# A change to a kernel

A Trainium2 kernel in raw Bass. Each change is traced through the code before it is run; then its result is given, and at the end why.

## The inputs

From the reference program:

~~~python
kernel_name = 'mk_flamingo_gated_d1_seqx_r4_bf30a1'
~~~

The reference program's inputs, by name, type and shape:

~~~text
x: float32 [16, 128, 256]
ctx_1024: float32 [16, 128, 256]
g_xattn: float32 [1]
g_ffn: float32 [1]
L0_xattn_W_reduce: float32 [256, 256]
L0_xattn_b_reduce: float32 [256]
L0_ffn_kernel: bfloat16 [256, 256]
L0_ffn_input_scale: float32 [1]
L0_ffn_kernel_scale: float32 [1]
L0_ffn_bias: bfloat16 [256]
~~~

## The kernel

This version passes the check below.

~~~python
from contextlib import ExitStack
import concourse.bass as bass
from concourse import mybir
F32 = mybir.dt.float32
BF16 = mybir.dt.bfloat16
FP8 = mybir.dt.float8e4
I32 = mybir.dt.int32
ALU = mybir.AluOpType
ACT = mybir.ActivationFunctionType
P = 128
WINDOW = 20
EPS = 1e-5
OUTSIDE = 1e30
ROUND_4_BITS = 1.5 * 2.0 ** 20
E4M3_LEAST_NORMAL = 2.0 ** -6
E4M3_LARGEST_FINITE = 3.4e38 / 464
CHIP_E4M3_LARGEST = 240.0
WARM_UP = 8
def flamingo_block(nc, x, x_t, ctx, ctx_t, w_t, small, ffn_consts, out):
    D = 256
    DC = D // P
    PAIR = 2 * D
    PAIRS = x.shape[1] // PAIR
    NB = 2
    LAST = PAIRS - 1
    assert x.shape[0] == P and PAIRS >= 8 and PAIRS % 2 == 0
    with ExitStack() as stack:
        def sb(name, shape, dt=F32):
            return stack.enter_context(nc.sbuf_tensor(name, shape, dt))
        def bank(name, shape, dt=F32):
            return stack.enter_context(nc.psum_tensor(name, shape, dt))
        def sem(name):
            return stack.enter_context(nc.semaphore(name))
        x_sb = sb("x_sb", [P, PAIRS * PAIR])
        ctx_sb = sb("ctx_sb", [P, PAIRS * PAIR])
        ctxt_sb = sb("ctxt_sb", [P, PAIRS * PAIR])
        xt_sb = sb("xt_sb", [P, 2, DC, NB, P])
        keys_sb = sb("keys_sb", [P, 2, DC, NB, P])
        neg_sb = sb("neg_sb", [P, 2, NB, P])
        probs_sb = sb("probs_sb", [P, 2, NB, P])
        probst_sb = sb("probst_sb", [P, 2, NB, P])
        normed_sb = sb("normed_sb", [P, 2, NB, DC, P], BF16)
        quant_sb = sb("quant_sb", [P, 2, NB, DC, P], FP8)
        scaled_sb = sb("scaled_sb", [P, NB, DC * P])
        wide_sb = sb("wide_sb", [P, 2, NB, DC, P], BF16)
        y_sb = sb("y_sb", [P, 2, NB, D], BF16)
        negmin_sb = sb("negmin_sb", [P, 2, NB])
        rowsum_sb = sb("rowsum_sb", [P, 2, NB])
        recip_sb = sb("recip_sb", [P, 2, NB])
        bn1_sb = sb("bn1_sb", [P, 2, NB, 6])
        mv1_sb = sb("mv1_sb", [P, 2, NB, 2])
        var1_sb = sb("var1_sb", [P, 2, NB])
        rstd1_sb = sb("rstd1_sb", [P, 2, NB])
        bn2_sb = sb("bn2_sb", [P, 2, NB, 6])
        mv2_sb = sb("mv2_sb", [P, 2, NB, 2])
        var2_sb = sb("var2_sb", [P, 2, NB])
        negmean2_sb = sb("negmean2_sb", [P, 2, NB])
        rstd2_sb = sb("rstd2_sb", [P, 2, NB])
        w_sb = sb("w_sb", [P, DC, D])
        wc_sb = sb("wc_sb", [P, DC, D])
        wstat_sb = sb("wstat_sb", [P, DC + 1, 6])
        wmean_sb = sb("wmean_sb", [P, DC + 1, 2])
        small_sb = sb("small_sb", [P, 4 + DC + D])
        scal_sb = small_sb[:, 0:4]
        bcol_sb = small_sb[:, 4:4 + DC]
        brow_sb = small_sb[:, 4 + DC:4 + DC + D]
        bc_sb = sb("bc_sb", [P, DC])
        ffnc_sb = sb("ffnc_sb", [P, (DC + NB) * D], BF16)
        wf_sb = ffnc_sb[:, 0:DC * D]
        bias_sb = ffnc_sb[:, DC * D:(DC + NB) * D].rearrange("p (b f) -> p b f", b=NB)
        wq_sb = sb("wq_sb", [P, DC, D], BF16)
        tanh_sb = sb("tanh_sb", [P, 2])
        inv_sb = sb("inv_sb", [P, 2])
        prod_sb = sb("prod_sb", [P, 1])
        half_sb = sb("half_sb", [P, NB])
        band_sb = sb("band_sb", [P, P])
        ident_sb = sb("ident_sb", [P, P])
        identb_sb = sb("identb_sb", [P, P], BF16)
        is_wide_sb = sb("is_wide_sb", [P, 1], I32)
        wscaled_sb = sb("wscaled_sb", [P, DC * D])
        magic_sb = sb("magic_sb", [P, DC * D])
        rounded_sb = sb("rounded_sb", [P, DC * D], BF16)
        spoil_sb = sb("spoil_sb", [P, DC * D], BF16)
        warm_sb = sb("warm_sb", [P, PAIR], BF16)
        keys_ps = bank("keys_ps", [P, DC, NB * P])
        scores_ps = [bank(f"scores_ps{h}", [P, 512]) for h in range(NB)]
        probst_ps = bank("probst_ps", [P, 4, P])
        attn_ps = [bank(f"attn_ps{h}", [P, 512]) for h in range(NB)]
        normedt_ps = bank("normedt_ps", [P, 2 * NB, DC, P], BF16)
        ffn_ps = bank("ffn_ps", [P, NB, D])
        def normedt_at(p, h):
            if p is LAST and h == 1:
                return scores_ps[1][:, 0:P].bitcast(BF16).rearrange("p (c r) -> p c r", c=DC)
            return normedt_ps[:, h]
        def keys_at(p, o):
            return ffn_ps[:, 0] if p is 0 and o == 1 else keys_ps[:, o, :]
        def ffn_at(p, h):
            return scores_ps[0][:, 0:D] if p is LAST and h == 1 else ffn_ps[:, h, :]
        x_landed = [sem("x_landed0"), sem("x_landed1")]
        xt_landed = [sem("xt_landed0"), sem("xt_landed1")]
        ctx_landed = [sem("ctx_landed0"), sem("ctx_landed1")]
        ctxt_landed = [sem("ctxt_landed0"), sem("ctxt_landed1")]
        w_landed = [sem("w_landed0"), sem("w_landed1")]
        small_landed = sem("small_landed")
        ffn_landed = sem("ffn_landed")
        stored = sem("stored")
        pool_step = sem("pool_step")
        consts_made = sem("consts_made")
        tanh_made = sem("tanh_made")
        scales_made = sem("scales_made")
        w_centred = sem("w_centred")
        b_centred = sem("b_centred")
        zeros_made = sem("zeros_made")
        wide_decided = sem("wide_decided")
        magic_made = sem("magic_made")
        weights_rounded = sem("weights_rounded")
        dve_step = sem("dve_step")
        wq_made = sem("wq_made")
        keys_done = sem("keys_done")
        keys_copied = sem("keys_copied")
        scores_done = sem("scores_done")
        masked = sem("masked")
        probs_done = sem("probs_done")
        probst_done = sem("probst_done")
        probst_copied = sem("probst_copied")
        attn_done = sem("attn_done")
        recip_done = sem("recip_done")
        resid_done = sem("resid_done")
        bn1_done = sem("bn1_done")
        stats1_done = sem("stats1_done")
        var1_done = sem("var1_done")
        rstd1_done = sem("rstd1_done")
        bn2_done = sem("bn2_done")
        stats2_done = sem("stats2_done")
        var2_done = sem("var2_done")
        rstd2_done = sem("rstd2_done")
        var2_last = sem("var2_last")
        normed = sem("normed")
        normedt_done = sem("normedt_done")
        quantized = sem("quantized")
        scaled_done = sem("scaled_done")
        ffn_done = sem("ffn_done")
        y_copied = sem("y_copied")
        y_biased = sem("y_biased")
        result_done = sem("result_done")
        block = stack.enter_context(nc.Block())
        def landed_count(p, parity):
            return (p - parity) * 8 + 16
        def run(engine, step, first, last, lo, hi):
            for i in range(first, lo):
                step(i, i % 2)
            for i in range(lo, hi, 2):
                step(i, lo % 2, full=True)
                step(i + 1, (lo + 1) % 2, full=True)
            for i in range(hi, last + 1):
                step(i, i % 2)
        def take_magic(link, u, magic):
            link(nc.vector.tensor_scalar(magic.bitcast(I32), u.bitcast(I32), 0x7F800000, None, ALU.bitwise_and))
            return nc.vector.tensor_scalar(magic, magic, E4M3_LEAST_NORMAL, ROUND_4_BITS, ALU.max, ALU.mult)
        def spoil_overflows(link, rounded, zeros_or_nan, out_e4m3):
            link(nc.vector.tensor_scalar(zeros_or_nan, rounded, E4M3_LARGEST_FINITE, 0.0, ALU.mult, ALU.mult))
            return nc.vector.tensor_tensor(out_e4m3, rounded, zeros_or_nan, ALU.add)
        def branch(engine, program):
            engine.wait_ge(wide_decided, 1)
            is_wide = engine.value_load(is_wide_sb[0:1, 0:1], min_val=0, max_val=1)
            with engine.If(is_wide == 0):
                program(False)
            with engine.Else():
                program(True)
        def cols(p, start, size):
            return bass.ds(p * PAIR + start, size)
        @block.sync
        def _(sp):
            def load(p, parity, first=False):
                for dst, src, landed in ((ctxt_sb, ctx_t, ctxt_landed), (x_sb, x, x_landed), (ctx_sb, ctx, ctx_landed)):
                    if not first:
                        sp.wait_ge(landed[parity], landed_count(p - 2, parity))
                    sp.dma_start(dst[:, cols(p, 0, PAIR)], src[:, cols(p, 0, PAIR)]).then_inc(landed[parity], 16)
                    if dst is ctxt_sb:
                        if not first:
                            sp.wait_ge(scores_done, (p - 2) * NB + NB)
                        sp.dma_start(xt_sb[:, parity].rearrange("p c b r -> p (c b r)"),
                                     x_t[:, cols(p, 0, PAIR)]).then_inc(xt_landed[parity], 16)
                        if first and p == 0:
                            sp.dma_start(ffnc_sb[:, :], ffn_consts).then_inc(ffn_landed, 16)
            def store(p):
                sp.wait_ge(result_done, p * NB + NB)
                sp.dma_start(out[:, cols(p, 0, PAIR)], x_sb[:, cols(p, 0, PAIR)]).then_inc(stored, 16)
            def store_last(h):
                sp.wait_ge(result_done, LAST * NB + h + 1)
                sp.dma_start(out[:, cols(LAST, h * D, D)], x_sb[:, cols(LAST, h * D, D)]).then_inc(stored, 16)
            def step(i, parity, full=False):
                if full or i + 2 < PAIRS:
                    load(i + 2, parity)
                if full or i >= 3:
                    store(i - 3)
            for c in range(DC):
                sp.dma_start(w_sb[:, c, :], w_t[:, c * D:(c + 1) * D]).then_inc(w_landed[c], 16)
            sp.dma_start(small_sb[:, :], small).then_inc(small_landed, 16)
            load(0, 0, first=True)
            load(1, 1, first=True)
            run(sp, step, 0, PAIRS + 1, 3, 5)
            for h in range(NB):
                store_last(h)
            sp.wait_ge(stored, 16 * (LAST + NB))
        @block.gpsimd
        def _(pool):
            made = [0]
            def link(ins):
                made[0] += 1
                ins.then_inc(pool_step, 1)
                pool.wait_ge(pool_step, made[0])
            link(nc.gpsimd.memset(ident_sb[:, :], 0.0))
            link(nc.gpsimd.affine_select(out=ident_sb[:, :], in_=ident_sb[:, :], compare_op=ALU.not_equal, fill=1.0,
                                         base=0, pattern=[[-1, P]], channel_multiplier=1))
            link(nc.gpsimd.memset(half_sb[:, :], -0.5))
            link(nc.gpsimd.memset(band_sb[:, :], 0.0))
            link(nc.gpsimd.affine_select(out=band_sb[:, :], in_=band_sb[:, :], compare_op=ALU.is_ge, fill=OUTSIDE,
                                         base=WINDOW, pattern=[[-1, P]], channel_multiplier=1))
            link(nc.gpsimd.affine_select(out=band_sb[:, :], in_=band_sb[:, :], compare_op=ALU.is_ge, fill=OUTSIDE,
                                         base=WINDOW, pattern=[[1, P]], channel_multiplier=-1))
            nc.gpsimd.tensor_copy(identb_sb[:, :], ident_sb[:, :]).then_inc(consts_made, 1)
            def rstd1(p, s):
                pool.wait_ge(stats1_done, p * NB + NB)
                nc.gpsimd.tensor_scalar(var1_sb[:, s, :], mv1_sb[:, s, :, 1], 1.0, EPS,
                                        ALU.mult, ALU.add).then_inc(var1_done, 1)
                pool.wait_ge(var1_done, p + 1)
                nc.gpsimd.tensor_tensor(rstd1_sb[:, s, :], var1_sb[:, s, :], half_sb[:, :],
                                        ALU.pow).then_inc(rstd1_done, 1)
            def norm2(p, s):
                pool.wait_ge(stats2_done, p * NB + NB)
                nc.gpsimd.tensor_scalar(var2_sb[:, s, :], mv2_sb[:, s, :, 1], 1.0, EPS,
                                        ALU.mult, ALU.add).then_inc(var2_done, 1)
                nc.gpsimd.tensor_scalar(negmean2_sb[:, s, :], mv2_sb[:, s, :, 0], -1.0, 0.0,
                                        ALU.mult, ALU.add).then_inc(var2_done, 1)
                pool.wait_ge(var2_done, p * 2 + 2)
                nc.gpsimd.tensor_tensor(rstd2_sb[:, s, :], var2_sb[:, s, :], half_sb[:, :],
                                        ALU.pow).then_inc(rstd2_done, 1)
                pool.wait_ge(rstd2_done, p + 1)
                for h in range(NB):
                    nc.gpsimd.tensor_scalar(normed_sb[:, s, h].rearrange("p c r -> p (c r)"), x_sb[:, cols(p, h * D, D)],
                                            negmean2_sb[:, s, h:h + 1], rstd2_sb[:, s, h:h + 1],
                                            ALU.add, ALU.mult).then_inc(normed, 1)
            def step(i, parity, full=False):
                if full or i + 1 < PAIRS:
                    rstd1(i + 1, 1 - parity)
                if full or i >= 1:
                    norm2(i - 1, 1 - parity)
            pool.wait_ge(small_landed, 16)
            nc.gpsimd.tensor_scalar(is_wide_sb[:, :], scal_sb[:, 2:3], scal_sb[:, 2:3], (CHIP_E4M3_LARGEST ** 2) ** -1 * D,
                                    ALU.mult, ALU.is_lt).then_inc(wide_decided, 1)
            def round_weights_end():
                pool.wait_ge(magic_made, 1)
                nc.gpsimd.tensor_tensor(wscaled_sb[:, :], wscaled_sb[:, :], magic_sb[:, :],
                                        ALU.add).then_inc(weights_rounded, 1)
                pool.wait_ge(weights_rounded, 1)
                nc.gpsimd.tensor_tensor(rounded_sb[:, :], wscaled_sb[:, :], magic_sb[:, :],
                                        ALU.subtract).then_inc(weights_rounded, 1)
            rstd1(0, 0)
            round_weights_end()
            run(pool, step, 0, LAST, 1, 7)
            for h in range(NB):
                pool.wait_ge(var2_last, h + 1)
                nc.gpsimd.tensor_tensor(rstd2_sb[:, LAST % 2, h:h + 1], var2_sb[:, LAST % 2, h:h + 1], half_sb[:, 0:1],
                                        ALU.pow).then_inc(rstd2_done, 1)
        @block.scalar
        def _(act):
            nc.scalar.preload_act_table(ACT.Exp)
            act.wait_ge(small_landed, 16)
            nc.scalar.activation(tanh_sb[:, :], scal_sb[:, 0:2], ACT.Tanh).then_inc(tanh_made, 1)
            def copy_keys(p, s):
                for c in range(DC):
                    act.wait_ge(keys_done, p + DC if p != 0 else c + 1)
                    ins = nc.scalar.activation(keys_sb[:, s, c].rearrange("p b k -> p (b k)"), keys_at(p, c),
                                               ACT.Identity, bias=bc_sb[:, c:c + 1])
                ins.then_inc(keys_copied, 1)
            def softmax(p, s):
                for h in range(NB):
                    act.wait_ge(masked, p * NB + h + 1)
                    nc.scalar.activation(probs_sb[:, s, h], neg_sb[:, s, h], ACT.Exp, bias=negmin_sb[:, s, h:h + 1],
                                         scale=-1.0, accum_out=rowsum_sb[:, s, h:h + 1]).then_inc(probs_done, 1)
            def copy_probst(p, s):
                act.wait_ge(probst_done, p + 1)
                if p is 0:
                    act.wait_ge(tanh_made, 1)
                nc.scalar.activation(probst_sb[:, s], probst_ps[:, 0:NB, :], ACT.Copy,
                                     scale=tanh_sb[:, 0:1]).then_inc(probst_copied, 1)
            def scale_wide(p, h):
                nc.scalar.activation(scaled_sb[:, h], normedt_at(p, h).rearrange("p c r -> p (c r)"), ACT.Copy,
                                     scale=inv_sb[:, 0:1]).then_inc(scaled_done, 1)
            def quantize(p, s, wide):
                act.wait_ge(normedt_done, p + 1)
                if p is 0:
                    act.wait_ge(scales_made, 2)
                if wide:
                    for h in range(NB):
                        scale_wide(p, h)
                    return
                nc.scalar.activation(quant_sb[:, s].rearrange("p b c r -> p (b c r)"),
                                     normedt_ps[:, 0:NB].rearrange("p b c r -> p (b c r)"), ACT.Copy,
                                     scale=inv_sb[:, 0:1], saturate=False).then_inc(quantized, 1)
            def copy_y(p, s):
                act.wait_ge(ffn_done, p + 1)
                if p >= 2:
                    act.wait_ge(result_done, (p - 1) * NB)
                nc.scalar.activation(y_sb[:, s], ffn_ps[:, :, :], ACT.Copy, scale=prod_sb[:, 0:1]).then_inc(y_copied, 1)
            def quantize_last(h, wide):
                act.wait_ge(normedt_done, LAST + h + 1)
                if wide:
                    scale_wide(LAST, h)
                    return
                nc.scalar.activation(quant_sb[:, LAST % 2, h], normedt_at(LAST, h), ACT.Copy,
                                     scale=inv_sb[:, 0:1], saturate=False).then_inc(quantized, 1)
            def copy_y_last(h):
                act.wait_ge(ffn_done, LAST + h + 1)
                act.wait_ge(result_done, (LAST - 1) * NB)
                nc.scalar.activation(y_sb[:, LAST % 2, h], ffn_at(LAST, h), ACT.Copy,
                                     scale=prod_sb[:, 0:1]).then_inc(y_copied, 1)
            def program(wide):
                def step(i, parity, full=False):
                    if full or i < PAIRS:
                        softmax(i, parity)
                    if full or i >= 2:
                        quantize(i - 2, parity, wide)
                    if full or i < PAIRS:
                        copy_probst(i, parity)
                    if full or i + 1 < PAIRS:
                        copy_keys(i + 1, 1 - parity)
                    if full or i >= 2:
                        copy_y(i - 2, parity)
                act.wait_ge(b_centred, 1)
                copy_keys(0, 0)
                run(act, step, 0, PAIRS, 2, 6)
                for h in range(NB):
                    quantize_last(h, wide)
                for h in range(NB):
                    copy_y_last(h)
            branch(act, program)
        @block.vector
        def _(dve):
            made = [0]
            def link(ins):
                made[0] += 1
                ins.then_inc(dve_step, 1)
                dve.wait_ge(dve_step, made[0])
            def centre_weights():
                for c in range(DC):
                    dve.wait_ge(w_landed[c], 16)
                    link(nc.vector.bn_stats(wstat_sb[:, c, :], w_sb[:, c, :]))
                    link(nc.vector.bn_aggr(wmean_sb[:, c, :], wstat_sb[:, c, :]))
                    nc.vector.tensor_scalar(wc_sb[:, c, :], w_sb[:, c, :], wmean_sb[:, c, 0:1], -1.0,
                                            ALU.subtract, ALU.mult).then_inc(w_centred, 1)
            def centre_bias():
                dve.wait_ge(small_landed, 16)
                link(nc.vector.bn_stats(wstat_sb[:, DC, :], brow_sb))
                link(nc.vector.bn_aggr(wmean_sb[:, DC, :], wstat_sb[:, DC, :]))
                nc.vector.tensor_scalar(bc_sb[:, :], bcol_sb, wmean_sb[:, DC, 0:1], -1.0,
                                        ALU.subtract, ALU.mult).then_inc(b_centred, 1)
            def scales():
                nc.vector.tensor_scalar(prod_sb[:, :], scal_sb[:, 2:3], scal_sb[:, 3:4], None,
                                        ALU.mult).then_inc(scales_made, 1)
                nc.vector.reciprocal(inv_sb[:, :], scal_sb[:, 2:4]).then_inc(scales_made, 1)
            def round_weights():
                dve.wait_ge(ffn_landed, 16)
                dve.wait_ge(scales_made, 2)
                link(nc.vector.tensor_scalar(wscaled_sb[:, :], wf_sb, inv_sb[:, 1:2], None, ALU.mult))
                take_magic(link, wscaled_sb[:, :], magic_sb[:, :]).then_inc(magic_made, 1)
            def finish_weights():
                dve.wait_ge(weights_rounded, 2)
                spoil_overflows(link, rounded_sb[:, :], spoil_sb[:, :],
                                wq_sb[:, :, :].rearrange("p c f -> p (c f)")).then_inc(wq_made, 1)
            def bn1(p, s, h):
                if h == 0:
                    dve.wait_ge(x_landed[s], landed_count(p, s))
                nc.vector.bn_stats(bn1_sb[:, s, h, :], x_sb[:, cols(p, h * D, D)]).then_inc(bn1_done, 1)
            def aggr1(p, s):
                dve.wait_ge(bn1_done, p * NB + NB)
                for h in range(NB):
                    nc.vector.bn_aggr(mv1_sb[:, s, h, :], bn1_sb[:, s, h, :]).then_inc(stats1_done, 1)
            def mask(p, s):
                dve.wait_ge(rstd1_done, p + 1)
                for h in range(NB):
                    dve.wait_ge(scores_done, p * NB + h + 1)
                    nc.vector.tensor_tensor_reduce(neg_sb[:, s, h], scores_ps[h][:, 0:P], band_sb[:, :],
                                                   rstd1_sb[:, s, h:h + 1], 3e38, ALU.add, ALU.min,
                                                   negmin_sb[:, s, h:h + 1]).then_inc(masked, 1)
            def residual(p, s):
                dve.wait_ge(recip_done, p + 1)
                for h in range(NB):
                    dve.wait_ge(attn_done, p * NB + h + 1)
                    xs = x_sb[:, cols(p, h * D, D)]
                    nc.vector.scalar_tensor_tensor(out=xs, in0=attn_ps[h][:, 0:D], scalar=recip_sb[:, s, h:h + 1], in1=xs,
                                                   op0=ALU.mult, op1=ALU.add).then_inc(resid_done, 1)
            def bn2(p, s, h):
                dve.wait_ge(resid_done, p * NB + h + 1)
                nc.vector.bn_stats(bn2_sb[:, s, h, :], x_sb[:, cols(p, h * D, D)]).then_inc(bn2_done, 1)
            def aggr2(p, s):
                dve.wait_ge(bn2_done, p * NB + NB)
                for h in range(NB):
                    nc.vector.bn_aggr(mv2_sb[:, s, h, :], bn2_sb[:, s, h, :]).then_inc(stats2_done, 1)
            def reciprocal(p, s):
                dve.wait_ge(probs_done, p * NB + NB)
                nc.vector.reciprocal(recip_sb[:, s, :], rowsum_sb[:, s, :]).then_inc(recip_done, 1)
            def add_bias(p, s):
                dve.wait_ge(y_copied, p + 1)
                nc.vector.tensor_tensor(y_sb[:, s], y_sb[:, s], bias_sb, ALU.add).then_inc(y_biased, 1)
            def result(p, s, h):
                dve.wait_ge(y_biased, p + 1 + (h if p is LAST else 0))
                xs = x_sb[:, cols(p, h * D, D)]
                nc.vector.scalar_tensor_tensor(out=xs, in0=y_sb[:, s, h], scalar=tanh_sb[:, 1:2], in1=xs,
                                               op0=ALU.mult, op1=ALU.add).then_inc(result_done, 1)
            def round_wide(p, s, h):
                dve.wait_ge(scaled_done, p * NB + h + 1)
                magic, rounded = magic_sb[:, 0:DC * P], rounded_sb[:, 0:DC * P]
                link(take_magic(link, scaled_sb[:, h], magic))
                link(nc.vector.tensor_tensor(scaled_sb[:, h], scaled_sb[:, h], magic, ALU.add))
                link(nc.vector.tensor_tensor(rounded, scaled_sb[:, h], magic, ALU.subtract))
                ins = spoil_overflows(link, rounded, spoil_sb[:, 0:DC * P],
                                      wide_sb[:, s, h].rearrange("p c r -> p (c r)"))
                if p is LAST or h == NB - 1:
                    ins.then_inc(quantized, 1)
            def variance_last(h):
                s = LAST % 2
                dve.wait_ge(bn2_done, LAST * NB + h + 1)
                nc.vector.bn_aggr(mv2_sb[:, s, h, :], bn2_sb[:, s, h, :]).then_inc(stats2_done, 1)
                dve.wait_ge(stats2_done, LAST * NB + h + 1)
                nc.vector.tensor_scalar(var2_sb[:, s, h:h + 1], mv2_sb[:, s, h, 1:2], EPS, None,
                                        ALU.add).then_inc(var2_last, 1)
            def norm_last(h):
                s = LAST % 2
                dve.wait_ge(rstd2_done, LAST + h + 1)
                nc.vector.tensor_scalar(normed_sb[:, s, h].rearrange("p c r -> p (c r)"), x_sb[:, cols(LAST, h * D, D)],
                                        mv2_sb[:, s, h, 0:1], rstd2_sb[:, s, h:h + 1],
                                        ALU.subtract, ALU.mult).then_inc(normed, 1)
            def finish_last(h):
                s = LAST % 2
                dve.wait_ge(y_copied, LAST + h + 1)
                nc.vector.tensor_tensor(y_sb[:, s, h], y_sb[:, s, h], bias_sb[:, h], ALU.add).then_inc(y_biased, 1)
                result(LAST, s, h)
            def program(wide):
                made[0] = steps_before
                def step(i, parity, full=False):
                    other = 1 - parity
                    if full or i >= 1:
                        residual(i - 1, other)
                    if full or i < PAIRS:
                        mask(i, parity)
                    if full or i + 1 < PAIRS:
                        bn1(i + 1, other, 0)
                        bn1(i + 1, other, 1)
                    if full or i >= 1:
                        bn2(i - 1, other, 0)
                    if full or i + 1 < PAIRS:
                        aggr1(i + 1, other)
                    if full or i >= 1:
                        bn2(i - 1, other, 1)
                    if full or i < PAIRS:
                        reciprocal(i, parity)
                    if full or i >= 1:
                        aggr2(i - 1, other)
                    if full or i >= 3:
                        add_bias(i - 3, other)
                    if full or i >= 3:
                        for h in range(NB):
                            result(i - 3, other, h)
                    if i is 0:
                        finish_weights()
                    if wide and i >= 2:
                        for h in range(NB):
                            round_wide(i - 2, parity, h)
                bn1(0, 0, 0)
                bn1(0, 0, 1)
                aggr1(0, 0)
                round_weights()
                dve.wait_ge(tanh_made, 1)
                dve.wait_ge(consts_made, 1)
                run(dve, step, 0, LAST, 3, 7)
                residual(LAST, LAST % 2)
                for h in range(NB):
                    bn2(LAST, LAST % 2, h)
                    variance_last(h)
                norm_last(0)
                add_bias(LAST - 2, LAST % 2)
                norm_last(1)
                for h in range(NB):
                    result(LAST - 2, LAST % 2, h)
                if wide:
                    for h in range(NB):
                        round_wide(LAST - 1, 1 - LAST % 2, h)
                add_bias(LAST - 1, 1 - LAST % 2)
                for h in range(NB):
                    result(LAST - 1, 1 - LAST % 2, h)
                for h in range(NB):
                    if wide:
                        round_wide(LAST, LAST % 2, h)
                    finish_last(h)
            nc.vector.memset(warm_sb[:, :].bitcast(F32), 0.0).then_inc(zeros_made, 1)
            centre_weights()
            centre_bias()
            scales()
            steps_before = made[0]
            branch(dve, program)
        @block.tensor
        def _(pe):
            def keys(p, s, o):
                if o == 0:
                    pe.wait_ge(ctxt_landed[s], landed_count(p, s))
                    if p is not 0:
                        pe.wait_ge(keys_copied, p)
                for c in range(DC):
                    if p is 0 and o == 0:
                        pe.wait_ge(w_centred, c + 1)
                    ins = nc.tensor.matmul(keys_at(p, o), wc_sb[:, c, o * P:(o + 1) * P],
                                           ctxt_sb[:, cols(p, c * NB * P, NB * P)],
                                           start=(c == 0), stop=(c == DC - 1))
                if o == DC - 1 or p is 0:
                    ins.then_inc(keys_done, 1)
            def scores(p, s):
                pe.wait_ge(xt_landed[s], landed_count(p, s))
                pe.wait_ge(keys_copied, p + 1)
                if p is not 0:
                    pe.wait_ge(masked, p * NB)
                for h in range(NB):
                    for c in range(DC):
                        ins = nc.tensor.matmul(scores_ps[h][:, 0:P], xt_sb[:, s, c, h, :], keys_sb[:, s, c, h, :],
                                               start=(c == 0), stop=(c == DC - 1))
                    ins.then_inc(scores_done, 1)
            def transpose_probs(p, s):
                pe.wait_ge(probs_done, p * NB + NB)
                if p is not 0:
                    pe.wait_ge(probst_copied, p)
                for h in range(NB):
                    ins = nc.tensor.transpose(probst_ps[:, h, :], probs_sb[:, s, h], ident_sb[:, :])
                ins.then_inc(probst_done, 1)
            def attend(p, s):
                pe.wait_ge(ctx_landed[s], landed_count(p, s))
                pe.wait_ge(probst_copied, p + 1)
                if p is not 0:
                    pe.wait_ge(resid_done, p * NB)
                for h in range(NB):
                    nc.tensor.matmul(attn_ps[h][:, 0:D], probst_sb[:, s, h], ctx_sb[:, cols(p, h * D, D)],
                                     start=True, stop=True).then_inc(attn_done, 1)
            def transpose_normed(p, s, batches):
                pe.wait_ge(normed, p * NB + batches[-1] + 1)
                if p is LAST and batches[0] == 1:
                    pe.wait_ge(masked, PAIRS * NB)
                elif p is not 0:
                    pe.wait_ge(quantized, p)
                for h in batches:
                    for c in range(DC):
                        ins = nc.tensor.transpose(normedt_at(p, h)[:, c, :], normed_sb[:, s, h, c, :], identb_sb[:, :])
                ins.then_inc(normedt_done, 1)
            def ffn(p, s, batches, wide):
                pe.wait_ge(quantized, p + 1 + (batches[0] if p is LAST else 0))
                if p is 0:
                    pe.wait_ge(wq_made, 1)
                elif p is LAST and batches[0] == 1:
                    pe.wait_ge(masked, PAIRS * NB)
                else:
                    pe.wait_ge(y_copied, p)
                for h in batches:
                    for c in range(DC):
                        ins = nc.tensor.matmul(ffn_at(p, h), (wide_sb if wide else quant_sb)[:, s, h, c, :], wq_sb[:, c, :],
                                               start=(c == 0), stop=(c == DC - 1))
                ins.then_inc(ffn_done, 1)
            def program(wide):
                def step(i, parity, full=False):
                    if full or i < PAIRS:
                        scores(i, parity)
                    if full or i + 1 < PAIRS:
                        keys(i + 1, 1 - parity, 0)
                    if full or i >= 2:
                        transpose_normed(i - 2, parity, range(NB))
                    if full or i < PAIRS:
                        transpose_probs(i, parity)
                    if full or i + 1 < PAIRS:
                        keys(i + 1, 1 - parity, 1)
                    if full or i >= 2:
                        ffn(i - 2, parity, range(NB), wide)
                    if full or i < PAIRS:
                        attend(i, parity)
                pe.wait_ge(consts_made, 1)
                run(pe, step, 0, PAIRS, 2, 6)
                for h in range(NB):
                    transpose_normed(LAST, LAST % 2, [h])
                for h in range(NB):
                    ffn(LAST, LAST % 2, [h], wide)
            pe.wait_ge(zeros_made, 1)
            for _ in range(WARM_UP):
                nc.tensor.matmul(attn_ps[0][:, 0:PAIR], warm_sb[:, 0:P], warm_sb[:, :], start=True, stop=True)
            for o in range(DC):
                keys(0, 0, o)
            branch(pe, program)
def kernel(x, ctx_1024, g_xattn, g_ffn, L0_xattn_W_reduce, L0_xattn_b_reduce, L0_ffn_kernel, L0_ffn_input_scale,
           L0_ffn_kernel_scale, L0_ffn_bias):
    import numpy as np
    import concourse.bacc as bacc
    from concourse.bass_utils import run_bass_kernel_spmd
    x, ctx, w, wf = (np.asarray(a) for a in (x, ctx_1024, L0_xattn_W_reduce, L0_ffn_kernel))
    B, S, D = x.shape
    chunks = D // P
    def rows(a):
        return np.ascontiguousarray(a.transpose(1, 0, 2).reshape(S, B * D))
    def features(a):
        return np.ascontiguousarray(a.reshape(B // 2, 2, S, chunks, P).transpose(4, 0, 3, 1, 2).reshape(P, B * D))
    def across(a):
        return np.broadcast_to(np.asarray(a), (P, a.shape[0]))
    arrays = {
        "x": rows(x),
        "x_t": features(x),
        "ctx": rows(ctx),
        "ctx_t": features(ctx),
        "w_t": np.ascontiguousarray(w.T.reshape(chunks, P, D).transpose(1, 0, 2).reshape(P, chunks * D)),
        "small": np.concatenate([*(across(a) for a in (g_xattn, g_ffn, L0_ffn_input_scale, L0_ffn_kernel_scale)),
                                 np.asarray(L0_xattn_b_reduce).reshape(chunks, P).T, across(L0_xattn_b_reduce)], axis=1),
        "ffn_consts": np.concatenate([wf.reshape(chunks, P, D).transpose(1, 0, 2).reshape(P, chunks * D),
                                      across(L0_ffn_bias), across(L0_ffn_bias)], axis=1),
    }
    nc = bacc.Bacc("TRN2", target_bir_lowering=False, num_devices=1)
    args = [nc.dram_tensor(f"in_{name}", a.shape, mybir.dt.from_np(a.dtype), kind="ExternalInput").ap()
            for name, a in arrays.items()]
    out = nc.dram_tensor("out", (S, B * D), F32, kind="ExternalOutput").ap()
    flamingo_block(nc, *args, out)
    r = run_bass_kernel_spmd(nc, [{f"in_{name}": a for name, a in arrays.items()}], core_ids=[0])
    got = r.results[0]["out"]
    return np.ascontiguousarray(got.reshape(S, B, D).transpose(1, 0, 2))
~~~

## The check

Each version is built for the chip and then run in the instruction-level simulator with its race detector on. The run must end, and the outputs must be finite and agree with the reference within bounds. A version can fail by a data race, a semaphore race, a deadlock, NaN or inf, wrong values, a read of memory that it has not written, or a refusal by the build. The simulator fills memory that was never written with NaN and refuses most reads of bytes that still belong to an earlier tile.

## Change 1, to the kernel above

~~~diff
--- before.py
+++ after.py
@@ -23,6 +23,7 @@
     PAIRS = x.shape[1] // PAIR
     NB = 2
     LAST = PAIRS - 1
+    GATED = (LAST - 2, LAST - 1)
     assert x.shape[0] == P and PAIRS >= 8 and PAIRS % 2 == 0
     with ExitStack() as stack:
         def sb(name, shape, dt=F32):
@@ -44,6 +45,7 @@
         scaled_sb = sb("scaled_sb", [P, NB, DC * P])
         wide_sb = sb("wide_sb", [P, 2, NB, DC, P], BF16)
         y_sb = sb("y_sb", [P, 2, NB, D], BF16)
+        gated_sb = sb("gated_sb", [P, 2, NB * D])
         negmin_sb = sb("negmin_sb", [P, 2, NB])
         rowsum_sb = sb("rowsum_sb", [P, 2, NB])
         recip_sb = sb("recip_sb", [P, 2, NB])
@@ -89,13 +91,13 @@
         normedt_ps = bank("normedt_ps", [P, 2 * NB, DC, P], BF16)
         ffn_ps = bank("ffn_ps", [P, NB, D])
         def normedt_at(p, h):
-            if p is LAST and h == 1:
+            if p == LAST and h == 1:
                 return scores_ps[1][:, 0:P].bitcast(BF16).rearrange("p (c r) -> p c r", c=DC)
             return normedt_ps[:, h]
         def keys_at(p, o):
-            return ffn_ps[:, 0] if p is 0 and o == 1 else keys_ps[:, o, :]
+            return ffn_ps[:, 0] if p == 0 and o == 1 else keys_ps[:, o, :]
         def ffn_at(p, h):
-            return scores_ps[0][:, 0:D] if p is LAST and h == 1 else ffn_ps[:, h, :]
+            return scores_ps[0][:, 0:D] if p == LAST and h == 1 else ffn_ps[:, h, :]
         x_landed = [sem("x_landed0"), sem("x_landed1")]
         xt_landed = [sem("xt_landed0"), sem("xt_landed1")]
         ctx_landed = [sem("ctx_landed0"), sem("ctx_landed1")]
@@ -143,17 +145,11 @@
         y_copied = sem("y_copied")
         y_biased = sem("y_biased")
         result_done = sem("result_done")
+        gated = sem("gated")
+        gated_added = sem("gated_added")
         block = stack.enter_context(nc.Block())
         def landed_count(p, parity):
             return (p - parity) * 8 + 16
-        def run(engine, step, first, last, lo, hi):
-            for i in range(first, lo):
-                step(i, i % 2)
-            for i in range(lo, hi, 2):
-                step(i, lo % 2, full=True)
-                step(i + 1, (lo + 1) % 2, full=True)
-            for i in range(hi, last + 1):
-                step(i, i % 2)
         def take_magic(link, u, magic):
             link(nc.vector.tensor_scalar(magic.bitcast(I32), u.bitcast(I32), 0x7F800000, None, ALU.bitwise_and))
             return nc.vector.tensor_scalar(magic, magic, E4M3_LEAST_NORMAL, ROUND_4_BITS, ALU.max, ALU.mult)
@@ -186,20 +182,26 @@
             def store(p):
                 sp.wait_ge(result_done, p * NB + NB)
                 sp.dma_start(out[:, cols(p, 0, PAIR)], x_sb[:, cols(p, 0, PAIR)]).then_inc(stored, 16)
+            def store_gated(p):
+                sp.wait_ge(gated_added, p - GATED[0] + 1)
+                sp.dma_start(out[:, cols(p, 0, PAIR)], x_sb[:, cols(p, 0, PAIR)]).then_inc(stored, 16)
             def store_last(h):
-                sp.wait_ge(result_done, LAST * NB + h + 1)
+                sp.wait_ge(result_done, GATED[0] * NB + h + 1)
                 sp.dma_start(out[:, cols(LAST, h * D, D)], x_sb[:, cols(LAST, h * D, D)]).then_inc(stored, 16)
-            def step(i, parity, full=False):
-                if full or i + 2 < PAIRS:
+            def step(i, parity):
+                if i + 2 < PAIRS:
                     load(i + 2, parity)
-                if full or i >= 3:
+                if i >= 3:
                     store(i - 3)
             for c in range(DC):
                 sp.dma_start(w_sb[:, c, :], w_t[:, c * D:(c + 1) * D]).then_inc(w_landed[c], 16)
             sp.dma_start(small_sb[:, :], small).then_inc(small_landed, 16)
             load(0, 0, first=True)
             load(1, 1, first=True)
-            run(sp, step, 0, PAIRS + 1, 3, 5)
+            for i in range(PAIRS):
+                step(i, i % 2)
+            for p in GATED:
+                store_gated(p)
             for h in range(NB):
                 store_last(h)
             sp.wait_ge(stored, 16 * (LAST + NB))
@@ -241,10 +243,10 @@
                     nc.gpsimd.tensor_scalar(normed_sb[:, s, h].rearrange("p c r -> p (c r)"), x_sb[:, cols(p, h * D, D)],
                                             negmean2_sb[:, s, h:h + 1], rstd2_sb[:, s, h:h + 1],
                                             ALU.add, ALU.mult).then_inc(normed, 1)
-            def step(i, parity, full=False):
-                if full or i + 1 < PAIRS:
+            def step(i, parity):
+                if i + 1 < PAIRS:
                     rstd1(i + 1, 1 - parity)
-                if full or i >= 1:
+                if i >= 1:
                     norm2(i - 1, 1 - parity)
             pool.wait_ge(small_landed, 16)
             nc.gpsimd.tensor_scalar(is_wide_sb[:, :], scal_sb[:, 2:3], scal_sb[:, 2:3], (CHIP_E4M3_LARGEST ** 2) ** -1 * D,
@@ -258,11 +260,16 @@
                                         ALU.subtract).then_inc(weights_rounded, 1)
             rstd1(0, 0)
             round_weights_end()
-            run(pool, step, 0, LAST, 1, 7)
+            for i in range(PAIRS):
+                step(i, i % 2)
             for h in range(NB):
                 pool.wait_ge(var2_last, h + 1)
                 nc.gpsimd.tensor_tensor(rstd2_sb[:, LAST % 2, h:h + 1], var2_sb[:, LAST % 2, h:h + 1], half_sb[:, 0:1],
                                         ALU.pow).then_inc(rstd2_done, 1)
+            for p in GATED:
+                pool.wait_ge(gated, p - GATED[0] + 1)
+                xs = x_sb[:, cols(p, 0, PAIR)]
+                nc.gpsimd.tensor_tensor(xs, xs, gated_sb[:, p % 2], ALU.add).then_inc(gated_added, 1)
         @block.scalar
         def _(act):
             nc.scalar.preload_act_table(ACT.Exp)
@@ -281,7 +288,7 @@
                                          scale=-1.0, accum_out=rowsum_sb[:, s, h:h + 1]).then_inc(probs_done, 1)
             def copy_probst(p, s):
                 act.wait_ge(probst_done, p + 1)
-                if p is 0:
+                if p == 0:
                     act.wait_ge(tanh_made, 1)
                 nc.scalar.activation(probst_sb[:, s], probst_ps[:, 0:NB, :], ACT.Copy,
                                      scale=tanh_sb[:, 0:1]).then_inc(probst_copied, 1)
@@ -290,7 +297,7 @@
                                      scale=inv_sb[:, 0:1]).then_inc(scaled_done, 1)
             def quantize(p, s, wide):
                 act.wait_ge(normedt_done, p + 1)
-                if p is 0:
+                if p == 0:
                     act.wait_ge(scales_made, 2)
                 if wide:
                     for h in range(NB):
@@ -313,28 +320,37 @@
                                      scale=inv_sb[:, 0:1], saturate=False).then_inc(quantized, 1)
             def copy_y_last(h):
                 act.wait_ge(ffn_done, LAST + h + 1)
-                act.wait_ge(result_done, (LAST - 1) * NB)
+                act.wait_ge(gated, 1)
                 nc.scalar.activation(y_sb[:, LAST % 2, h], ffn_at(LAST, h), ACT.Copy,
                                      scale=prod_sb[:, 0:1]).then_inc(y_copied, 1)
+            def gate(p):
+                act.wait_ge(y_biased, p + 1)
+                nc.scalar.activation(gated_sb[:, p % 2], y_sb[:, p % 2].rearrange("p b f -> p (b f)"), ACT.Copy,
+                                     scale=tanh_sb[:, 1:2]).then_inc(gated, 1)
             def program(wide):
-                def step(i, parity, full=False):
-                    if full or i < PAIRS:
-                        softmax(i, parity)
-                    if full or i >= 2:
+                def step(i, parity):
+                    softmax(i, parity)
+                    if 2 <= i < LAST:
                         quantize(i - 2, parity, wide)
-                    if full or i < PAIRS:
-                        copy_probst(i, parity)
-                    if full or i + 1 < PAIRS:
+                    copy_probst(i, parity)
+                    if i < LAST:
                         copy_keys(i + 1, 1 - parity)
-                    if full or i >= 2:
+                    if 2 <= i < LAST:
                         copy_y(i - 2, parity)
                 act.wait_ge(b_centred, 1)
                 copy_keys(0, 0)
-                run(act, step, 0, PAIRS, 2, 6)
-                for h in range(NB):
-                    quantize_last(h, wide)
-                for h in range(NB):
-                    copy_y_last(h)
+                for i in range(PAIRS):
+                    step(i, i % 2)
+                quantize(GATED[0], GATED[0] % 2, wide)
+                copy_y(GATED[0], GATED[0] % 2)
+                quantize(GATED[1], GATED[1] % 2, wide)
+                gate(GATED[0])
+                quantize_last(0, wide)
+                copy_y(GATED[1], GATED[1] % 2)
+                quantize_last(1, wide)
+                copy_y_last(0)
+                gate(GATED[1])
+                copy_y_last(1)
             branch(act, program)
         @block.vector
         def _(dve):
@@ -405,7 +421,7 @@
                 dve.wait_ge(y_copied, p + 1)
                 nc.vector.tensor_tensor(y_sb[:, s], y_sb[:, s], bias_sb, ALU.add).then_inc(y_biased, 1)
             def result(p, s, h):
-                dve.wait_ge(y_biased, p + 1 + (h if p is LAST else 0))
+                dve.wait_ge(y_biased, p + 1 + (h if p == LAST else 0))
                 xs = x_sb[:, cols(p, h * D, D)]
                 nc.vector.scalar_tensor_tensor(out=xs, in0=y_sb[:, s, h], scalar=tanh_sb[:, 1:2], in1=xs,
                                                op0=ALU.mult, op1=ALU.add).then_inc(result_done, 1)
@@ -417,7 +433,7 @@
                 link(nc.vector.tensor_tensor(rounded, scaled_sb[:, h], magic, ALU.subtract))
                 ins = spoil_overflows(link, rounded, spoil_sb[:, 0:DC * P],
                                       wide_sb[:, s, h].rearrange("p c r -> p (c r)"))
-                if p is LAST or h == NB - 1:
+                if p == LAST or h == NB - 1:
                     ins.then_inc(quantized, 1)
             def variance_last(h):
                 s = LAST % 2
@@ -439,31 +455,28 @@
                 result(LAST, s, h)
             def program(wide):
                 made[0] = steps_before
-                def step(i, parity, full=False):
+                def step(i, parity):
                     other = 1 - parity
-                    if full or i >= 1:
+                    if i >= 1:
                         residual(i - 1, other)
-                    if full or i < PAIRS:
-                        mask(i, parity)
-                    if full or i + 1 < PAIRS:
+                    mask(i, parity)
+                    if i < LAST:
                         bn1(i + 1, other, 0)
                         bn1(i + 1, other, 1)
-                    if full or i >= 1:
+                    if i >= 1:
                         bn2(i - 1, other, 0)
-                    if full or i + 1 < PAIRS:
+                    if i < LAST:
                         aggr1(i + 1, other)
-                    if full or i >= 1:
+                    if i >= 1:
                         bn2(i - 1, other, 1)
-                    if full or i < PAIRS:
-                        reciprocal(i, parity)
-                    if full or i >= 1:
+                    reciprocal(i, parity)
+                    if i >= 1:
                         aggr2(i - 1, other)
-                    if full or i >= 3:
+                    if i >= 3:
                         add_bias(i - 3, other)
-                    if full or i >= 3:
                         for h in range(NB):
                             result(i - 3, other, h)
-                    if i is 0:
+                    if i == 0:
                         finish_weights()
                     if wide and i >= 2:
                         for h in range(NB):
@@ -474,22 +487,19 @@
                 round_weights()
                 dve.wait_ge(tanh_made, 1)
                 dve.wait_ge(consts_made, 1)
-                run(dve, step, 0, LAST, 3, 7)
+                for i in range(PAIRS):
+                    step(i, i % 2)
                 residual(LAST, LAST % 2)
                 for h in range(NB):
                     bn2(LAST, LAST % 2, h)
                     variance_last(h)
                 norm_last(0)
-                add_bias(LAST - 2, LAST % 2)
+                add_bias(GATED[0], GATED[0] % 2)
                 norm_last(1)
-                for h in range(NB):
-                    result(LAST - 2, LAST % 2, h)
                 if wide:
                     for h in range(NB):
-                        round_wide(LAST - 1, 1 - LAST % 2, h)
-                add_bias(LAST - 1, 1 - LAST % 2)
-                for h in range(NB):
-                    result(LAST - 1, 1 - LAST % 2, h)
+                        round_wide(GATED[1], GATED[1] % 2, h)
+                add_bias(GATED[1], GATED[1] % 2)
                 for h in range(NB):
                     if wide:
                         round_wide(LAST, LAST % 2, h)
@@ -505,20 +515,20 @@
             def keys(p, s, o):
                 if o == 0:
                     pe.wait_ge(ctxt_landed[s], landed_count(p, s))
-                    if p is not 0:
+                    if p != 0:
                         pe.wait_ge(keys_copied, p)
                 for c in range(DC):
-                    if p is 0 and o == 0:
+                    if p == 0 and o == 0:
                         pe.wait_ge(w_centred, c + 1)
                     ins = nc.tensor.matmul(keys_at(p, o), wc_sb[:, c, o * P:(o + 1) * P],
                                            ctxt_sb[:, cols(p, c * NB * P, NB * P)],
                                            start=(c == 0), stop=(c == DC - 1))
-                if o == DC - 1 or p is 0:
+                if o == DC - 1 or p == 0:
                     ins.then_inc(keys_done, 1)
             def scores(p, s):
                 pe.wait_ge(xt_landed[s], landed_count(p, s))
                 pe.wait_ge(keys_copied, p + 1)
-                if p is not 0:
+                if p != 0:
                     pe.wait_ge(masked, p * NB)
                 for h in range(NB):
                     for c in range(DC):
@@ -527,7 +537,7 @@
                     ins.then_inc(scores_done, 1)
             def transpose_probs(p, s):
                 pe.wait_ge(probs_done, p * NB + NB)
-                if p is not 0:
+                if p != 0:
                     pe.wait_ge(probst_copied, p)
                 for h in range(NB):
                     ins = nc.tensor.transpose(probst_ps[:, h, :], probs_sb[:, s, h], ident_sb[:, :])
@@ -535,26 +545,26 @@
             def attend(p, s):
                 pe.wait_ge(ctx_landed[s], landed_count(p, s))
                 pe.wait_ge(probst_copied, p + 1)
-                if p is not 0:
+                if p != 0:
                     pe.wait_ge(resid_done, p * NB)
                 for h in range(NB):
                     nc.tensor.matmul(attn_ps[h][:, 0:D], probst_sb[:, s, h], ctx_sb[:, cols(p, h * D, D)],
                                      start=True, stop=True).then_inc(attn_done, 1)
             def transpose_normed(p, s, batches):
                 pe.wait_ge(normed, p * NB + batches[-1] + 1)
-                if p is LAST and batches[0] == 1:
+                if p == LAST and batches[0] == 1:
                     pe.wait_ge(masked, PAIRS * NB)
-                elif p is not 0:
+                elif p != 0:
                     pe.wait_ge(quantized, p)
                 for h in batches:
                     for c in range(DC):
                         ins = nc.tensor.transpose(normedt_at(p, h)[:, c, :], normed_sb[:, s, h, c, :], identb_sb[:, :])
                 ins.then_inc(normedt_done, 1)
             def ffn(p, s, batches, wide):
-                pe.wait_ge(quantized, p + 1 + (batches[0] if p is LAST else 0))
-                if p is 0:
+                pe.wait_ge(quantized, p + 1 + (batches[0] if p == LAST else 0))
+                if p == 0:
                     pe.wait_ge(wq_made, 1)
-                elif p is LAST and batches[0] == 1:
+                elif p == LAST and batches[0] == 1:
                     pe.wait_ge(masked, PAIRS * NB)
                 else:
                     pe.wait_ge(y_copied, p)
@@ -564,23 +574,24 @@
                                                start=(c == 0), stop=(c == DC - 1))
                 ins.then_inc(ffn_done, 1)
             def program(wide):
-                def step(i, parity, full=False):
-                    if full or i < PAIRS:
-                        scores(i, parity)
-                    if full or i + 1 < PAIRS:
+                def step(i, parity):
+                    scores(i, parity)
+                    if i < LAST:
                         keys(i + 1, 1 - parity, 0)
-                    if full or i >= 2:
+                    if 2 <= i < LAST:
                         transpose_normed(i - 2, parity, range(NB))
-                    if full or i < PAIRS:
-                        transpose_probs(i, parity)
-                    if full or i + 1 < PAIRS:
+                    transpose_probs(i, parity)
+                    if i < LAST:
                         keys(i + 1, 1 - parity, 1)
-                    if full or i >= 2:
+                    if 2 <= i < LAST:
                         ffn(i - 2, parity, range(NB), wide)
-                    if full or i < PAIRS:
-                        attend(i, parity)
+                    attend(i, parity)
                 pe.wait_ge(consts_made, 1)
-                run(pe, step, 0, PAIRS, 2, 6)
+                for i in range(PAIRS):
+                    step(i, i % 2)
+                for p in GATED:
+                    transpose_normed(p, p % 2, range(NB))
+                    ffn(p, p % 2, range(NB), wide)
                 for h in range(NB):
                     transpose_normed(LAST, LAST % 2, [h])
                 for h in range(NB):
~~~

### Trace

1. Hunks in order, with the smallest legal size PAIRS=8, so LAST=7 and GATED=(5,6).
 - New `gated_sb` [P,2,512] F32, 4 KiB per partition; new semaphores `gated` and `gated_added`.
 - Every `is` / `is not` on `p` or `i` becomes `==` / `!=`; `run` goes, and plain `for i in range(PAIRS)` loops replace it.
 - SP: `store_gated` for pairs 5 and 6; `store_last` waits on a lower `result_done`.
 - Pool: a tail loop adds `gated_sb` into `x_sb`.
 - ACT: `gate`; steps 2..6 only for `quantize`/`copy_y`; a hand-ordered tail; `copy_y_last` waits `gated`.
 - DVE: `result` is dropped for pairs 5 and 6; the biases remain.
 - PE: `transpose_normed`/`ffn` run in steps 2..6 only; pairs 5 and 6 follow the loop.

2. Do the `==` forms change any branch? `p` and `LAST` are small integers, so the same branches are taken: `keys_at(0,1)` is still `ffn_ps[:, 0]`, `normedt_at(7,1)` still bank `scores_ps[1]`.

3. Store and result counts. DVE steps 3..7 run `result(0..4)`, leaving `result_done` at 10; `finish_last` makes 11 and 12. `store_last` waits `GATED[0] * NB + h + 1` = 11, 12. SP steps 3..7 store pairs 0..4 (five), then two gated and two halves: nine. The final wait is `16 * (LAST + NB)` = 16·9. These agree.

4. `y_sb` slots. `copy_y(5)` waits `result_done` 8, which is `result(3)`, the former tenant of slot 1. `copy_y(6)` waits 10, which is `result(4)`, tenant of slot 0. `copy_y_last` reuses slot 1 after pair 5; its reader is now `gate(5)`, and `act.wait_ge(gated, 1)` is met only by that gate. `gate(6)` waits `y_biased` 7, which is `add_bias(6)`. `y_copied` runs 5 from the loop, then 6, 7, 8, 9, as `finish_last` expects. Closed.

5. Pool tail. `gate(p)` writes `gated_sb[:, p % 2]`, all 512 columns, then increments `gated`; Pool waits 1, then 2. The slots 1 and 0 are written once each before being read. `xs` was last written by `residual(p)`, and its `resid_done`, `bn2` and `aggr2` precede `add_bias(p)` on DVE. Pool's own `norm2(p)` reads `xs` on the same partitions, so each core reads its own share, and the transposes it feeds led to `y_copied`. All operands are SBUF, legal for GpSimd. `store_gated` waits `gated_added` 1, 2.

6. Does the tail deadlock? PE order after `attend(7)` is T5, F5, T6, F6, T7a, T7b, F7a, F7b. T5 waits `quantized` 5, available from step 6. F5 waits `quantized` 6 (ACT `quantize(5)`) and `y_copied` 5. F6 waits `quantized` 7 and `y_copied` 6; ACT issues `copy_y(5)` then `quantize(6)`, both needing only T5, F5, T6. `gate(5)` needs DVE's `add_bias(5)`, which follows `norm_last(0)`, which needs `rstd2_done` 8 from Pool after `variance_last(0)`. None of that depends on `gate(5)`. In the wide branch DVE step 7 holds on `scaled_done` for pair 5; ACT reaches it after `copy_probst(7)`, and PE after `attend(7)`, which needs `residual(6)`, issued earlier in that same DVE step. No cycle is found.

7. PSUM in the tail. T6 into `normedt_ps` waits `quantized` 6; T7a waits 7; T7b uses `scores_ps[1]` after `masked` 16. F6 waits `y_copied` 6, F7a waits 7, F7b uses `scores_ps[0]` after `masked` 16. Each is behind its last reader.

8. `normed_sb` slots: what frees a slot for its next writer? Pair p uses slot p%2, read by `transpose_normed(p)`. Neither `norm2` nor `norm_last` waits on `normedt_done` or `quantized`, so protection comes only through a chain. Middle trip: `norm2(6)` writes slot 0 after `stats2_done` 14, from `aggr2(6)`, from `residual(6)`, from `attend(6)`. PE's step 6 issues `transpose_normed(4, ...)` before `attend(6)`, and the Trainium skill's TensorE page says matmuls complete in program order. So the slot-0 readers are finished.

9. Same question for the last pair. `norm_last(0)` on DVE writes `normed_sb[:, 1, 0]`, whose former tenant is pair 5. Its chain is `dve.wait_ge(rstd2_done, LAST + h + 1)` = 8, from Pool's tail pow after `var2_last` 1, from `bn2(7,0)`, from `residual(7)`, from `attn_done` 15 and 16, from `attend(7)`. Formerly step 7 issued `transpose_normed(5)` before `attend(7)`. Now `if 2 <= i < LAST` skips it at i=7, and T5 is issued after `attend(7)`. The chain therefore no longer covers T5.

10. Does any other line order T5 before `norm_last(0)`? `add_bias(5)` waits `y_copied` 6, which follows F5 and so T5, but it sits after `norm_last(0)`; it protects only `norm_last(1)`. DVE's earlier waits include `result(4)` (`y_biased` 5), `mask(7)`, `reciprocal(7)`, all before T5. Pool's `norm2(6)` waits only `stats2_done`. In the narrow branch nothing connects them: PE reading `normed_sb[:, 1, 0, c, :]` and DVE rewriting it are unordered. T5 probably runs first in time, with finite values, but no wait says so.

11. Is the wide branch different? There `round_wide(5)` in DVE step 7 waits `scaled_done` 11 and 12, from `scale_wide(5, h)`, from `normedt_done` 6, from T5. That orders the pair. The branch depends on `s*s < 256/240²`, that is s below about 0.067; the drawn scale is not printed. The wide path is the fallback for small scales, so the narrow one is the likelier run.

12. Weighing: counts, slots of `y_sb` and `gated_sb`, PSUM banks and progress all close. The moved `transpose_normed(5)` removes the only ordering before `norm_last(0)` overwrites slot 1, half 0. A race detector is forecast to report that SBUF write against the PE read, unless the input scale selects the wide program.

Verdict before the run: it fails with a data race (chance of passing: 10 in 100).

### Result

The version failed with a data race.

~~~text
RaceCondition: Single-core race (core 0)
WRITE(mv2_sb) without proper synchronization with prior op READ(mv2_sb) which is Pool instruction #57, but this WRITE is only synchronized with Pool instructions through #56.
Prior Instruction I-231 :  PL TensorScalarPtr wait:S[stats2_done]>=12 out=[dt.float32@var2_sb_set+2:[[4, 128], [1, 2]]] in=[dt.float32@mv2_sb_set+5:[[8, 128], [2, 2]], 1, 0.00001] op0=AluOpType.mult reverse0=False op1=AluOpType.add reverse1=False apply_transpose=False is_tensor_scalar_addr=False is_scalar_tensor_tensor=False is_tensor_tensor_scan=False negate_second_output=False  update:S[var2_done]++1
Current Instruction I-814 : DVE BNStatsAggregate wait:S[bn2_done]>=15 out=[dt.float32@mv2_sb_set+4:[[8, 128], [1, 2]]] in=[dt.float32@bn2_sb_set+12:[[24, 128], [1, 6]]]  update:S[stats2_done]++1
~~~

## Trying a fix

The current instruction waits `bn2_done` >= 15, so with `LAST` = 7 it is `bn_aggr` in `variance_last(0)`, writing `mv2_sb` slot 1. The prior Pool read waits `stats2_done` >= 12, which is `norm2(5)` making `var2_sb` from the same slot. Before the change, `normed` 12 released `transpose_normed(5)`, issued ahead of `attend(7)`, whose `attn_done` released `residual(7)` and this write. The line `if 2 <= i < LAST` moved that transpose behind `attend(7)`. Step 9 names the lost chain, but for `normed_sb`; `mv2_sb` and `var2_sb` lost it too. A repair needs DVE ordered after `norm2(5)` and its transposes before `variance_last(0)`. Waiting for `normed` 12 would leave `norm_last(0)` unordered; `normedt_done` 6 covers both.

~~~diff
--- before.py
+++ after.py
@@ -491,4 +491,5 @@
                     step(i, i % 2)
                 residual(LAST, LAST % 2)
+                dve.wait_ge(normedt_done, GATED[0] + 1)
                 for h in range(NB):
                     bn2(LAST, LAST % 2, h)
~~~

The wait for 6 is met by `transpose_normed(5)`, itself behind `normed` 12, so the rewrites of `mv2_sb`, `var2_sb` and `normed_sb` slot 1 all follow their readers. Later `normedt_done` increments come from PE after the counted one. The transpose needs `quantized` 5 and `attend(7)`, both reachable before DVE stops here, so no cycle appears. The wide branch already waits for these transposes. The remaining risk is another dependence through the moved tail that the first report hid. Chance of passing: 88 in 100.

The patched version passed the check.

The run confirms that the one wait clears the reported race and uncovers no later failure in the program it took; the patched version was not run on a chip. It cures the fault: `normedt_done` 6 follows the readers of pair 5 in all three buffers. It also orders more than the fault needs: `bn2` and `variance_last(0)` of the last pair now wait for the transposes too. The try asked too much in wanting the transposes before `variance_last(0)`: that write needs only the reads of `norm2(5)` finished, and the transposes need only precede the writes of `normed_sb` slot 1, the first of which is `norm_last(0)`. The `normed_sb` gap was never reported alone.

## Why change 1 failed

The rule comes from code and message: a slot may be rewritten only when the write is ordered after the slot's last reader, directly or through a chain. Before the change, `transpose_normed(5)`, issued ahead of `attend(7)`, gave that cover without a wait of its own on DVE.

The values on a chip can come out wrong: the Trainium skill's architecture page calls engines independent and unsynced access a real hazard. A late Pool would take pair 7's statistics for pair 5 (not run).

The trace in hindsight. Steps 9 and 10 decided it. They found the lost chain, but applied it to `normed_sb` alone. The reported pair, on `mv2_sb`, comes earlier on DVE and was not examined. The `normed_sb` gap follows from the code; the patched version closes it with the same wait.

Step 6 is false in "both needing only T5, F5, T6": `copy_y(5)` also waits `result_done` 8. Step 10 is false in "waits only `stats2_done`": `norm2(6)` also waits `var2_done` 14 and `rstd2_done` 7, both Pool's own. Step 12 forecast the wrong pair: the report names the DVE write of `mv2_sb` against a Pool read, not the write of `normed_sb` against the PE read.

Step 11 guessed the branch because the scale is not printed. The message fits the narrow program, since `round_wide(5)` would order the pair.

To carry over. When a consumer is moved behind another instruction on its queue, list every buffer whose reuse relied on that order, upstream statistics as well as the consumer's own input, and find the wait or chain that still puts each rewrite after the last reader.
